# A change to a kernel

A Trainium2 kernel in raw Bass. Each change is traced through the code before it is run; then its result is given, and at the end why.

## The inputs

From the reference program:

~~~python
kernel_name = 'mk_decoder_preln_d1_seqx_r2_c53a22'
~~~

The reference program's inputs, by name, type and shape:

~~~text
x: float32 [8, 224, 512]
ctx_1024: float32 [8, 750, 512]
mask_BxS2_bk0: bool [8, 750]
L0_attn_qkv_w: float32 [768, 512]
L0_attn_qkv_alpha: float32 [768, 1]
L0_attn_bias_q: float32 [1, 16, 1, 1]
L0_attn_bias_k: float32 [1, 16, 1, 1]
L0_attn_q_alpha: float32 [1, 16, 1, 1]
L0_attn_q_zp: float32 [1, 16, 1, 1]
L0_attn_k_alpha: float32 [1, 16, 1, 1]
L0_attn_k_zp: float32 [1, 16, 1, 1]
L0_attn_v_alpha: float32 [1, 16, 1, 1]
L0_attn_v_zp: float32 [1, 16, 1, 1]
L0_attn_attn_alpha: float32 [1, 16, 1, 1]
L0_attn_attn_zp: float32 [1, 16, 1, 1]
L0_attn_proj_w: float32 [512, 256]
L0_attn_proj_b: float32 [512]
L0_attn_proj_alpha: float32 [512, 1]
L0_xattn_Wq: float32 [512, 32]
L0_xattn_bq: float32 [32]
L0_xattn_Wk: float32 [512, 32]
L0_xattn_bk: float32 [32]
L0_xattn_Wv: float32 [512, 32]
L0_xattn_bv: float32 [32]
L0_xattn_Wout: float32 [512, 512]
L0_xattn_bout: float32 [512]
L0_ffn_gamma: float32 [512]
L0_ffn_beta: float32 [512]
L0_ffn_Wr: float32 [512, 8]
L0_ffn_br: float32 [8]
L0_ffn_W1: float32 [8, 512, 2048]
L0_ffn_b1: float32 [8, 2048]
L0_ffn_W2: float32 [8, 2048, 512]
L0_ffn_b2: float32 [8, 512]
~~~

## The kernel

This version passes the check below. Parts that the changes do not touch are left out, as marked.

~~~python
from contextlib import ExitStack
import concourse.bass as bass
from concourse import mybir
F32 = mybir.dt.float32
F16 = mybir.dt.float16
BF16 = mybir.dt.bfloat16
I32 = mybir.dt.int32
U32 = mybir.dt.uint32
U8 = mybir.dt.uint8
ALU = mybir.AluOpType
ACT = mybir.ActivationFunctionType
AX = mybir.AxisListType
# ... lines 13 to 18 left out
class Uses:
    def __init__(self, order):
        self.bank, self.nth, self.per_batch = {}, {}, {}
# ... lines 22 to 25 left out
    def before(self, name, n):
        return n * self.per_batch[self.bank[name]] + self.nth[name]
    def upto(self, name, n):
        return n * self.per_batch[self.bank[name]] + self.nth[name] + 1
def decoder_layer(nc, A, out, scr):
    BATCH, SEQ, DIM = A["x"].shape
# ... lines 32 to 36 left out
    PT = SEQ // 2
    TILES = BATCH * 2
# ... lines 39 to 44 left out
    EXPERTS, _, FF = A["W1"].shape
    SCALE = float(HD) ** -0.5
    INV_SQRT_DIM = float(DIM) ** -0.5
    assert PT == 112 and KT == 125 and DIM == 512 and HD == 16 and XD == 32 and EXPERTS == 8
    SLOT = 128
# ... lines 50 to 55 stand in the diff
    NSTAGE = 2
    EACH = 2
    ATT = 16
    STEPS = ATT + 8
# ... lines 60 to 68 left out
    EARLY = EACH * (BATCH - 2)
# ... lines 70 to 85 left out
    U = Uses(order)
    with ExitStack() as ctx:
        def sb(name, shape, dt):
            return ctx.enter_context(nc.sbuf_tensor(name, shape, dt))
        def sem(name):
            return ctx.enter_context(nc.semaphore(name))
        B = [ctx.enter_context(nc.psum_tensor(f"bank{i}", [128, 512], F32)) for i in range(8)]
        filled = [sem(f"filled{i}") for i in range(8)]
        drained = [sem(f"drained{i}") for i in range(8)]
        ident = sb("ident", [128, 128], F32)
        ident16 = sb("ident16", [128, 128], F16)
        ones16 = sb("ones16", [128, 128], F16)
        onesf = sb("onesf", [128, 128], F32)
        tri16 = sb("tri16", [128, 128], F16)
# ... lines 100 to 137 left out
        wr = sb("wr", [128, C4, EXPERTS], F32)
        mask8 = sb("mask8", [BATCH * KC, KT], U8)
# ... lines 140 to 150 stand in the diff
            def take(self, parts, n, dt=F32):
                words = n if dt in (F32, I32, U32) else (n + 1) // 2
                t = self.whole[0:parts, self.at:self.at + words]
                self.at += words
                assert self.at <= self.whole.shape[1], self.at
                return t if dt == F32 else t.bitcast(dt)
        lent = Region(w_exp[:, 1].rearrange("p a f n -> p (a f n)").bitcast(F32))
# ... lines 158 to 173 left out
        own = Region(work[:, :])
# ... lines 175 to 178 left out
        xs = own.take(PT, 4 * DIM, F16).rearrange("p (j c) -> p j c", j=2)
        ptb = own.take(PT, PRING * 4 * PT, F16).rearrange("p (r k h t) -> p r k h t", r=PRING, k=2, h=2)
        late = Region(w_exp[:, 0, 0, EARLY:FC].rearrange("p f n -> p (f n)").bitcast(F32))
        E2 = late.take(128, KC * SEQ).rearrange("p (k t) -> p k t", k=KC)
        late = Region(w_exp[:, 0, 1, EARLY:FC].rearrange("p f n -> p (f n)").bitcast(F32))
        def tokens_last(region):
            return region.take(128, 2 * SEQ, F16).rearrange("p (o t) -> p o t", o=2)
        def tokens_first(region):
            return region.take(PT, 2 * CH, F16).rearrange("p (j c) -> p j c", j=2)
# ... lines 188 to 193 stand in the diff
        zq = own.take(XD, SEQ)
        qnat = own.take(PT, 2 * XD).rearrange("p (j d) -> p j d", j=2)
# ... lines 196 to 228 left out
        ffn = Region(work[:, :])
        xg = ffn.take(128, 2 * DIM, F16)
        xgT = ffn.take(128, 8 * 128, F16).rearrange("p (c t) -> p c t", c=8)
        h32 = ffn.take(128, 2 * 512).rearrange("p (r n) -> p r n", r=2)
# ... lines 233 to 252 stand in the diff
        y1 = fin.take(PT, NOUT * DIM).rearrange("p (r c) -> p r c", r=NOUT)
        rs = fin.take(PT, NOUT * DIM).rearrange("p (r c) -> p r c", r=NOUT)
        oo = fin.take(PT, NOUT * DIM).rearrange("p (r c) -> p r c", r=NOUT)
        crow = fin.take(2 * EXPERTS, DIM)
        coefT = stage[0:2 * EXPERTS].rearrange("p s n -> p (s n)")[:, 0:TILES * PT].rearrange("p (t n) -> p t n", t=TILES)
# ... lines 258 to 268 stand in the diff
        prep_v = sem("prep_v")
        prep_p = sem("prep_p")
# ... lines 271 to 291 left out
        res_ready = sem("res_ready")
        xn4_ready = sem("xn4_ready")
# ... lines 294 to 313 stand in the diff
        xT_ready = sem("xT_ready")
        h_filled = sem("h_filled")
# ... lines 316 to 325 stand in the diff
        res_loaded = [sem(f"res_loaded{r}") for r in range(NOUT)]
# ... lines 327 to 348 stand in the diff
        w2_all = A["W2"].rearrange("e (f p) m -> p e f m", p=128)
        places = [stage[:, k, :] for k in range(NSTAGE)] + more_stage
        def load_piece(sp, e, f, k):
            sp.dma_start(places[k][:, 0:C4 * 128].rearrange("p (e f c m) -> p e f c m", e=1, f=1, c=C4),
                         w1_all[:, bass.ds(e, 1), bass.ds(f, 1)]).then_inc(piece_loaded[k], 16)
            sp.dma_start(places[k][:, C4 * 128:PIECE].unsqueeze(1).unsqueeze(1),
                         w2_all[:, bass.ds(e, 1), bass.ds(f, 1)]).then_inc(piece_loaded[k], 16)
# ... lines 356 to 362 left out
        def wait_apart(eng, *waits):
            waits = [(s, eng.to_reg(value)) for s, value in waits]
            eng.wait_ge(loaded, LOADED)
            for s, value in waits:
                eng.wait_ge(s, value)
# ... lines 368 to 394 left out
        LOADED = 16 * len(loads)
        def splits(n):
# ... lines 397 to 424 stand in the diff
                with nc.allow_non_contiguous_dma(reason="small parameter vectors"):
                    sp.dma_start(dst, src).then_inc(loaded, 16)
            def load_x(n):
                sp.dma_start(x_in.unsqueeze(1), x_rows[:, bass.ds(n, 1)]).then_inc(x_loaded, 16)
            def load_ctx(n):
                sp.dma_start(ctx_in.unsqueeze(1), ctx_rows[:, bass.ds(n, 1)]).then_inc(ctx_loaded, 16)
            def load_residual(n):
                sp.dma_start(xpb.unsqueeze(1), x_rows[:, bass.ds(n, 1)]).then_inc(xr_loaded, 16)
# ... lines 433 to 444 stand in the diff
                if more:
                    last = ("ctxT", KC - 1)
                    sp.wait_ge(filled[U.bank[last]], U.upto(last, n))
                    load_ctx(n + 1)
                if more_x:
                    sp.wait_ge(normed[0], n + 2)
# ... lines 451 to 456 stand in the diff
            load_x(0)
# ... lines 458 to 473 stand in the diff
            sp.wait_ge(picked, BATCH)
# ... lines 475 to 487 stand in the diff
                        sp.wait_ge(split_done, e * FC + i * RING + k - (RING - 1))
                        load_piece(sp, e, i * RING + k, k)
            wait_apart(sp, (y_stored, 16 * first_tile(sp, EXPERTS)))
            sp.dma_start(crow[EXPERTS:2 * EXPERTS, :], A["b2"]).then_inc(b2_loaded, 16)
            with sp.Fori(0, TILES // NOUT) as i:
                for r in range(NOUT):
                    sp.wait_ge(c_drained, NOUT * i)
                    sp.dma_start(rs[:, r:r + 1], res_all[:, bass.ds(NOUT * i + r, 1)]).then_inc(res_loaded[r], 16)
                for r in range(NOUT):
                    sp.wait_ge(c_drained, NOUT * i + r + 1)
                    sp.dma_start(out_all[:, bass.ds(NOUT * i + r, 1)], oo[:, r:r + 1]).then_inc(out_stored[r], 16)
            for r in range(NOUT):
                sp.wait_ge(out_stored[r], 16 * TILES // NOUT)
        @block.gpsimd
        def _(pool):
            g = nc.gpsimd
            g.memset(ident[:, :], 0.0).then_inc(consts, 1)
            g.memset(sel32[:, :], 0.0).then_inc(consts, 1)
            g.memset(ones16[:, :], 1.0).then_inc(consts, 1)
            g.memset(onesf[:, :], 1.0).then_inc(consts, 1)
            g.memset(tri16[:, :], 1.0).then_inc(consts, 1)
            g.memset(heads_of[:, :, :], 1.0).then_inc(consts, 1)
            g.memset(powm[:, :], -0.5).then_inc(consts, 1)
            g.memset(nmagic[:, :], -MAGIC).then_inc(consts, 1)
            g.memset(powh[:, :], 0.5).then_inc(consts, 1)
            g.memset(kneg[:, :], 0.0).then_inc(consts, 1)
# ... lines 514 to 521 stand in the diff
            g.affine_select(out=tri16[:, :], in_=tri16[:, :], compare_op=ALU.is_ge, fill=0.0, base=-1,
# ... lines 523 to 537 stand in the diff
                g.tensor_scalar(ve[:, k], mv[:, k, :, 1], EPS_LN, None, ALU.add).then_inc(eps_added[k], 1)
                pool.wait_ge(eps_added[k], n + 1)
                g.tensor_tensor(rstd[:, k], ve[:, k], powm[0:PT, :], ALU.pow).then_inc(rstd_ready[k], 1)
            def split_piece(w, e, f):
                k = f % RING
                before = EARLY // NSTAGE if k < NSTAGE else 0
                i = before + e * (FC // RING) + f // RING - EARLY // RING
                wait_apart(pool, (piece_loaded[k], 32 * i + 32))
                g.tensor_scalar(w[:, 0, f, :], places[k], 1.0, 0.0, ALU.mult, ALU.add).then_inc(high_done, 1)
                wait_apart(pool, (high_done, e * FC + f + 1))
                g.tensor_tensor(w[:, 1, f, :], places[k], w[:, 0, f, :], ALU.subtract).then_inc(split_done, 1)
            def project(q, n, b):
                if q == LN_AT:
                    rstd_of(0, n)
            def context(q, n, b):
                pass
            def early(q, n, b):
# ... lines 555 to 566 left out
            def late(q, n, b):
# ... lines 568 to 578 left out
            def cross(q, n, b):
# ... lines 580 to 586 left out
                if q == 6:
                    pool.wait_ge(drained[U.bank["var"]], U.upto("var", n))
# ... lines 589 to 593 left out
                if q in SPLIT_AT and splits(n):
                    k = SPLIT_AT[q]
                    f = bass.ds(EACH * n + k, 1)
# ... lines 597 to 613 stand in the diff
                for f in range(FC):
                    split_piece(w_exp[:, place], e, f)
            split_expert(1, 1, True)
# ... lines 617 to 622 stand in the diff
            for i in range(TILES):
                r = i % NOUT
                if i >= NOUT:
                    pool.wait_ge(c_drained, i - NOUT + 1)
                for k, y in ((0, y0), (1, y1)):
                    g.indirect_dma_start(y[:, r], None, scr["y"],
                                         bass.IndirectOffsetOnAxis(ap=pos[:, i, k:k + 1], axis=0)).then_inc(y_gathered[r], 16)
        @block.scalar
        def _(act):
# ... lines 632 to 634 left out
            def open_(u, n):
                act.wait_ge(filled[U.bank[u]], U.upto(u, n))
                return B[U.bank[u]]
            def copy_out(u, n, dst, src):
                act.wait_ge(filled[U.bank[u]], U.upto(u, n))
                s.activation(dst, src, ACT.Copy).then_inc(drained[U.bank[u]], 1)
            def project(q, n, b):
# ... lines 642 to 655 left out
            def context(q, n, b):
# ... lines 657 to 667 left out
            def early(q, n, b):
                if 4 <= q < ATT + 4 and q % 2 == 0:
                    u = ("pt", q - 4)
                    if q - 4 >= PRING:
                        act.wait_ge(av_done, n * ATT + q - 4 - PRING + 1)
                    bank = open_(u, n)
                    s.activation(ptb[:, (q - 4) % PRING].rearrange("p k h t -> p (k h t)"), bank[0:PT, 0:4 * PT],
                                 ACT.Identity, bias=nmagic[0:PT, 0:1]).then_inc(drained[U.bank[u]], 1)
                if q in (14, 22):
                    copy_out(("oT", q // 8 - 1), n, oT, B[3][:, 0:2 * PT].rearrange("p (c t) -> p c t", c=2))
            def late(q, n, b):
                if q < ATT:
                    u = ("s", q)
                    act.wait_ge(nb_ready, n * ATT + q + 1)
                    if q >= PRING:
                        act.wait_ge(affine_done, n * ATT + q - PRING + 1)
                    bank = open_(u, n)
                    for h in range(2):
                        H = 2 * (q % 8) + h
                        last = s.activation(Eb[0:PT, q % PRING, h], bank[0:PT, h * SEQ:(h + 1) * SEQ], ACT.Exp,
                                            bias=nb[:, q, h:h + 1], scale=cH[:, H:H + 1],
                                            accum_out=sums[:, q, h:h + 1])
                    last.then_inc(drained[U.bank[u]], 1)
# ... lines 691 to 698 stand in the diff
                if q == 2:
                    copy_out(("x2T", 0), n, x2T[:, :, 0:PT], B[5][:, 0:4 * PT].rearrange("p (c t) -> p c t", c=C4))
                if q == 4:
                    bank = open_("q2", n)
                    s.activation(q2, bank[0:XD, 0:SEQ], ACT.Identity, bias=bq2[:, 0:1]).then_inc(drained[5], 1)
                if q == 8:
                    copy_out("qn", n, qn, B[5][0:XD, 0:SEQ])
                if 9 <= q < 12:
                    a = q - 9
                    bank = open_(("st", a), n)
                    for k in (2 * a, 2 * a + 1):
                        last = s.activation(E2[0:KT, k], bank[0:KT, k % 2 * SEQ:(k % 2 + 1) * SEQ], ACT.Exp,
                                            bias=mbias[:, bass.ds(n * KC + k, 1)])
                    last.then_inc(drained[5], 1)
                if q == 13:
# ... lines 714 to 720 stand in the diff
                if q == 23:
                    act.wait_ge(mlg_ready, n + 1)
                    for j in range(2):
# ... lines 724 to 734 stand in the diff
            with act.Fori(0, EXPERTS) as e:
                with act.Fori(first_tile(act, e), first_tile(act, e + 1)) as i:
# ... lines 737 to 746 left out
                    act.dma_start(y_all[:, bass.ds(i, 1)], ysb.unsqueeze(1)).then_inc(y_stored, 16)
            tiles = first_tile(act, EXPERTS)
            wait_apart(act, (y_stored, 16 * tiles), (xg_loaded, 16 * tiles + 32))
# ... lines 750 to 754 left out
        def _(pe):
# ... lines 756 to 783 left out
            def project(q, n, b):
# ... lines 785 to 809 left out
            def context(q, n, b):
# ... lines 811 to 837 left out
            def early(q, n, b):
                pass
            def late(q, n, b):
# ... lines 841 to 850 left out
                if 3 <= q < ATT + 3:
                    bank = open_(("pt", q - 3), n)
                    pe.wait_ge(p_ready, n * ATT + q - 3 + 1)
# ... lines 854 to 858 left out
                if 4 <= q < ATT + 4:
                    r = q - 4
                    if r == 0:
# ... lines 862 to 867 stand in the diff
                        H = 2 * (r % 8) + h
# ... lines 869 to 879 left out
                if q in (13, 21):
                    j = q // 8 - 1
                    pe.wait_ge(drained[4], U.upto(("o", j), n))
# ... lines 883 to 886 left out
                if q in (14, 22):
                    j = q // 8 - 1
                    bank = open_(("pj", j), n)
                    pe.wait_ge(drained[3], U.upto(("oT", j), n))
# ... lines 891 to 893 left out
            def cross(q, n, b):
# ... lines 895 to 954 left out
                if q == 21:
                    bank = open_("lg", n)
                    for j in range(2):
                        for c in range(C4):
# ... lines 959 to 977 stand in the diff
                for place in range(2):
                    e, w = 2 * m + place, w_exp[:, place]
                    wait_apart(pe, (split_done, e * FC + FC))
                    with pe.Fori(first_tile(pe, e), first_tile(pe, e + 1)) as i:
# ... lines 982 to 1012 left out
        def _(dve):
            v = nc.vector
            class Chain:
                def __init__(self, s, n, per_batch):
                    self.s, self.base, self.k = s, n * per_batch, 0
                def __call__(self, ins, plain=False):
                    self.k += 1
                    ins.then_inc(self.s, 1)
                    if plain:
                        wait_apart(dve, (self.s, self.base + self.k))
                    else:
                        dve.wait_ge(self.s, self.base + self.k)
            prep = sem("prep_chain")
            chained = [0]
            def link(ins):
                chained[0] += 1
                ins.then_inc(prep, 1)
                dve.wait_ge(prep, chained[0])
# ... lines 1031 to 1093 left out
            chains = {}
            def project(q, n, b):
# ... lines 1096 to 1126 left out
            def context(q, n, b):
# ... lines 1128 to 1138 left out
            def early(q, n, b):
# ... lines 1140 to 1164 left out
            def late(q, n, b):
# ... lines 1166 to 1179 left out
            def cross(q, n, b):
# ... lines 1181 to 1243 left out
                if q == 22:
                    v.tensor_tensor(lg, open_("lg", n)[0:PT, 0:2 * EXPERTS].rearrange("p (j e) -> p j e", j=2),
                                    brb[:, :].unsqueeze(1).to_broadcast([PT, 2, EXPERTS]), ALU.add).then_inc(drained[5], 1)
                    dve.wait_ge(drained[5], U.upto("lg", n))
                    v.tensor_reduce(mlg, lg, AX.X, ALU.max, negate=True).then_inc(mlg_ready, 1)
                if q == 23:
# ... lines 1250 to 1261 left out
                    v.tensor_copy(score[:, bass.ds(2 * n, 2), :], top8[:, :, 0:2])
                    for j in range(2):
                        for k in range(2):
                            last = v.tensor_scalar(pick[:, bass.ds(2 * n + j, 1), k, :], iota8[:, :].unsqueeze(1),
# ... lines 1266 to 1272 stand in the diff
                ins.then_inc(route, 1)
                if plain:
# ... lines 1275 to 1307 stand in the diff
            for step in (1, 2, 4):
# ... lines 1309 to 1327 stand in the diff
            dve.wait_ge(routed, 1)
            drain_xT(0)
            with dve.Fori(0, first_tile(dve, EXPERTS)) as i:
                for g in range(4):
# ... lines 1332 to 1337 left out
                    v.tensor_tensor(hTl[:, fs], h, hTh[:, fs], ALU.subtract).then_inc(hs_ready, 1)
# ... lines 1339 to 1364 left out
def kernel(**inputs):
# ... lines 1366 to 1371 left out
    for short, name in _INS.items():
        a = _np.ascontiguousarray(inputs[name])
        arrays[f"in_{short}_dram"] = a
        args[short] = nc.dram_tensor(f"in_{short}_dram", a.shape, _mybir.dt.from_np(a.dtype), kind="ExternalInput").ap()
    batch, seq, dim = args["x"].shape
    tokens = batch * seq
# ... lines 1378 to 1385 stand in the diff
    out = nc.dram_tensor("out_0_dram", (tokens, dim), _mybir.dt.float32, kind="ExternalOutput").ap()
    decoder_layer(nc, args, out, scr)
    r = _run(nc, [arrays], core_ids=[0])
    return r.results[0]["out_0_dram"].reshape(batch, seq, dim)
~~~

## The check

Each version is built for the chip and then run in the instruction-level simulator with its race detector on. The run must end, and the outputs must be finite and agree with the reference within bounds. A version can fail by a data race, a semaphore race, a deadlock, NaN or inf, wrong values, a read of memory that it has not written, or a refusal by the build. The simulator fills memory that was never written with NaN and refuses most reads of bytes that still belong to an earlier tile. The race detector takes semaphore waits and drains, with what follows from them, as order. Queue order serves between TensorE's matmuls and transposes, except in the row-tile case below; on another engine it does not order a compute instruction's write after an earlier compute instruction's read, whatever the distance. It also counts as data races, when nothing orders them, two engines on one PSUM bank and 32-partition quadrant, reads included; two matmuls from different row tiles of one tiling mode into one bank and quadrant; and two Pool instructions in which different Q7 cores both read or both write the same 16 partitions, the cores being counted from each operand's start partition. A wait on an engine's compute instruction covers its earlier compute instructions. Most reads of SBUF or PSUM bytes last written under another tensor's name are refused, padding included.

## Change 1, to the kernel above

~~~diff
--- before.py
+++ after.py
@@ -50,6 +50,10 @@
     PICKS = 2 * BATCH * SEQ
     FFN_TILES = PICKS // SLOT + EXPERTS
     FEWEST_TILES = PICKS // SLOT + 1
+    SLICE = 240
+    CAP = BATCH * SLICE
+    CAP_TILES = CAP // SLOT
+    assert SLICE > SEQ and CAP % SLOT == 0
     FC = FF // 128
     PIECE = C4 * 128 + DIM
     RING = 4
@@ -140,11 +144,11 @@
         maskf = sb("maskf", [BATCH * KC, KT], F32)
         mbias = sb("mbias", [KT, BATCH * KC], F32)
         w_exp = sb("w_exp", [128, 2, 2, FC, PIECE], F16)
-        zeros16 = w_exp[:, 0, 0, 0, :]
+        zeros16 = sb("zeros16", [128, 2 * DIM], F16)
         stage = sb("stage", [128, NSTAGE, PIECE], F32)
         pick = sb("pick", [PT, TILES, 2, EXPERTS], F32)
         score = sb("score", [PT, TILES, 2], F32)
-        WORK_WORDS = 9220
+        WORK_WORDS = 9290
         class Region:
             def __init__(self, whole):
                 self.whole, self.at = whole, 0
@@ -188,6 +192,10 @@
         qes, qos, kTs, vTs = [[tokens_last(r) for r in (own, late)] for _ in range(4)]
         vNs, vzs = [[tokens_first(r) for r in (own, late)] for _ in range(2)]
         covC = own.take(XD, XD)
+        marks = own.take(PT, 2 * EXPERTS, F16).rearrange("p (j e) -> p j e", j=2)
+        slot = own.take(PT, 2 * EXPERTS).rearrange("p (j e) -> p j e", j=2)
+        prod = own.take(PT, 4 * EXPERTS).rearrange("p (j k e) -> p j k e", j=2, k=2)
+        place_now = own.take(PT, 4, U32).rearrange("p (j k) -> p j k", j=2)
         ksum = own.take(2 * XD, 2)
         kshift = own.take(2 * XD, 1)
         q2 = own.take(XD, SEQ)
@@ -233,20 +241,22 @@
         hTh = ffn.take(128, FC * 128, F16).rearrange("p (f t) -> p f t", f=FC)
         hTl = ffn.take(128, FC * 128, F16).rearrange("p (f t) -> p f t", f=FC)
         ysb = ffn.take(128, DIM)
-        marks = ffn.take(PT, TILES * EXPERTS, F16)
-        cum = [ffn.take(PT, TILES * EXPERTS).rearrange("p (t e) -> p t e", t=TILES) for _ in range(2)]
-        cnt = ffn.take(PT, TILES * EXPERTS).rearrange("p (t e) -> p t e", t=TILES)
-        slot_of = ffn.take(PT, TILES * EXPERTS).rearrange("p (t e) -> p t e", t=TILES)
-        prod = ffn.take(PT, TILES * 2 * EXPERTS).rearrange("p (t k e) -> p t k e", t=TILES, k=2)
-        posf = ffn.take(PT, TILES * 2).rearrange("p (t k) -> p t k", t=TILES)
+        more_stage = [ffn.take(128, PIECE) for _ in range(RING - NSTAGE)]
+        allp = ffn.take(PT, TILES * 2 * EXPERTS).rearrange("p (t k e) -> p t k e", t=TILES, k=2)
+        posy = ffn.take(PT, TILES * 2).rearrange("p (t k) -> p t k", t=TILES)
+        total = ffn.take(PT, EXPERTS)
         tot_i = ffn.take(PT, EXPERTS, I32)
         tl = ffn.take(PT, EXPERTS)
         ends = [ffn.take(PT, EXPERTS) for _ in range(2)]
         base = ffn.take(PT, EXPERTS)
-        base_row = ffn.take(PT, EXPERTS)
+        shift = ffn.take(PT, EXPERTS)
         zsel = ffn.take(EXPERTS, EXPERTS)
         zsum = ffn.take(EXPERTS, 1)
-        more_stage = [ffn.take(128, PIECE) for _ in range(RING - NSTAGE)]
+        NTAB = FFN_TILES + 2
+        tile_no = ffn.take(1, NTAB * EXPERTS).rearrange("p (t e) -> p t e", e=EXPERTS)
+        past = ffn.take(1, NTAB * EXPERTS).rearrange("p (t e) -> p t e", e=EXPERTS)
+        skip = ffn.take(1, EXPERTS)
+        tile_f = ffn.take(1, NTAB)
         NOUT = 4
         fin = Region(work[:, :])
         y0 = fin.take(PT, NOUT * DIM).rearrange("p (r c) -> p r c", r=NOUT)
@@ -258,11 +268,14 @@
         coef = sb("coef", [PT, TILES, 2 * EXPERTS], F32)
         ssum = sb("ssum", [PT, TILES], F32)
         pos = sb("pos", [PT, TILES, 2], U32)
+        posf = sb("posf", [PT, TILES, 2], F32)
+        taken = sb("taken", [PT, EXPERTS], F32)
+        first_place = sb("first_place", [PT, EXPERTS], F32)
+        xg_tile = sb("xg_tile", [1, FFN_TILES + 2], I32)
         zero_at = sb("zero_at", [EXPERTS, 1], U32)
         tile_tab = sb("tile_tab", [1, EXPERTS + 1], I32)
         b1raw = sb("b1raw", [128, 128], F32)
         b1T = sb("b1T", [128, EXPERTS * FC], F32)
-        xs_back = lent.whole[0:PT, 0:TILES * DIM].bitcast(F16).rearrange("p (t c) -> p t c", t=TILES)
         print("left", nc.sbuf_bytes_remaining, own.at, ffn.at, fin.at, lent.at, raw_at, q_at, prep.at)
         loaded = sem("loaded")
         consts = sem("consts")
@@ -294,20 +307,23 @@
         xsh_ready = sem("xsh_ready")
         xs_ready = sem("xs_ready")
         res_stored = sem("res_stored")
-        xs_stored = sem("xs_stored")
         mlg_ready = sem("mlg_ready")
         pe_ready = sem("pe_ready")
         picked = sem("picked")
         va = sem("va")
         vb = sem("vb")
         xr_loaded = sem("xr_loaded")
-        zero_filled = sem("zero_filled")
+        zero_filled = [sem(f"zero_filled{b}") for b in range(2)]
+        y_zeroed = sem("y_zeroed")
+        batch_marked = sem("batch_marked")
+        place_filled = sem("place_filled")
+        place_drained = sem("place_drained")
+        vp = sem("vp")
+        placed = sem("placed")
         piece_loaded = [sem(f"piece_loaded{k}") for k in range(RING)]
         high_done = sem("high_done")
         split_done = sem("split_done")
-        marked = sem("marked")
         routed = sem("routed")
-        back_loaded = sem("back_loaded")
         scattered = sem("scattered")
         xg_loaded = sem("xg_loaded")
         xT_filled = sem("xT_filled")
@@ -316,10 +332,12 @@
         relu_done = sem("relu_done")
         hh_ready = sem("hh_ready")
         hs_ready = sem("hs_ready")
+        y_placed = sem("y_placed")
         y_filled = sem("y_filled")
         y_drained = sem("y_drained")
         y_stored = sem("y_stored")
         crow_loaded = sem("crow_loaded")
+        numbered = sem("numbered")
         b2_loaded = sem("b2_loaded")
         coef_filled = sem("coef_filled")
         coefT_ready = sem("coefT_ready")
@@ -327,22 +345,20 @@
         y_gathered = [sem(f"y_gathered{r}") for r in range(NOUT)]
         c_filled = sem("c_filled")
         c_drained = sem("c_drained")
-        route_filled = sem("route_filled")
         route = sem("route")
         out_stored = [sem(f"out_stored{r}") for r in range(NOUT)]
         vc = sem("vc")
         vx = sem("vx")
-        VA_STEPS, VB_STEPS, VC_STEPS, VX_STEPS = 3, 2 * ATT, 12, 1
+        VA_STEPS, VB_STEPS, VC_STEPS, VX_STEPS, VP_STEPS = 3, 2 * ATT, 12, 1, 3
         PREP_V = 5
-        CONSTS = 24
+        CONSTS = 26
         block = ctx.enter_context(nc.Block())
         x_rows = A["x"].rearrange("b (j p) c -> p b j c", p=PT)
         ctx_rows = A["ctx"].rearrange("b (k p) c -> p b k c", p=KT)
         res_rows = scr["res"].rearrange("(b j p) c -> p b j c", p=PT, j=2)
-        xs_rows = scr["xs"].rearrange("(b j p) c -> p b j c", p=PT, j=2)
-        xs_all = scr["xs"].rearrange("(t p) c -> p t c", p=PT)
         res_all = scr["res"].rearrange("(t p) c -> p t c", p=PT)
         out_all = out.rearrange("(t p) c -> p t c", p=PT)
+        xg_slices = scr["xg"].rearrange("(e b h p) c -> p e (b h) c", e=EXPERTS, b=BATCH, h=2)
         xg_all = scr["xg"].rearrange("(t p) c -> p t c", p=SLOT)
         y_all = scr["y"].rearrange("(t p) c -> p t c", p=SLOT)
         w1_all = A["W1"].rearrange("e (c p) (f m) -> p e f c m", p=128, m=128)
@@ -397,28 +413,35 @@
             return not isinstance(n, int) or n < BATCH - 2
         def first_tile(eng, e):
             return eng.value_load(tile_tab[0:1, bass.ds(e, 1)], min_val=0, max_val=FFN_TILES)
-        def pipeline(eng, early, late, context, cross, project):
-            def batch(n, b, first=False, last=False):
+        def pipeline(eng, early, late, context, cross, place, project):
+            def batch(n, b, cross_too=True, place_too=True, last=False):
                 for q in range(STEPS + 1):
                     if q < STEPS:
                         early(q, n, b)
                     if q > 0:
                         context(q - 1, n, b)
-                        if not first:
+                        if cross_too:
                             cross(q - 1, n - 1, 1 - b)
+                        if place_too:
+                            place(q - 1, n - 2, b)
                         if not last:
                             project(q - 1, n + 1, 1 - b)
                     if q < STEPS:
                         late(q, n, b)
             for q in range(STEPS):
                 project(q, 0, 0)
-            batch(0, 0, first=True)
-            with eng.Fori(0, (BATCH - 2) // 2) as m:
+            batch(0, 0, cross_too=False, place_too=False)
+            batch(1, 1, place_too=False)
+            with eng.Fori(1, BATCH // 2 - 1) as m:
+                batch(2 * m, 0)
                 batch(2 * m + 1, 1)
-                batch(2 * m + 2, 0)
+            batch(BATCH - 2, 0)
             batch(BATCH - 1, 1, last=True)
             for q in range(STEPS):
+                place(q, BATCH - 2, 0)
                 cross(q, BATCH - 1, 1)
+            for q in range(STEPS):
+                place(q, BATCH - 1, 1)
         @block.sync
         def _(sp):
             for k, (dst, src) in enumerate(loads):
@@ -433,12 +456,16 @@
             def store_batch(n, b):
                 sp.wait_ge(res_ready, n + 1)
                 sp.dma_start(res_rows[:, bass.ds(n, 1)], x1s[b].unsqueeze(1)).then_inc(res_stored, 16)
-                sp.wait_ge(xs_ready, n + 1)
-                sp.dma_start(xs_rows[:, bass.ds(n, 1)], xs.unsqueeze(1)).then_inc(xs_stored, 16)
             def load_early(i):
                 for k in range(EACH):
                     sp.wait_ge(split_done, i)
                     load_piece(sp, 0, i + k, k)
+            def fill_zeros(n, b):
+                if not (isinstance(n, int) and n == 0):
+                    sp.wait_ge(scattered, 64 * (n - 1))
+                for h in range(2):
+                    sp.dma_start(xg_slices[:, :, bass.ds(2 * n + h, 1), :].rearrange("p e u c -> p (e u) c"),
+                                 zeros16[0:SLICE // 2, :].unsqueeze(1).to_broadcast([SLICE // 2, EXPERTS, 2 * DIM])).then_inc(zero_filled[b], 16)
             def batch(n, b, more_x=True, more=True, before=True):
                 if before and more:
                     load_early(EACH * (n - 1))
@@ -451,6 +478,7 @@
                     load_x(n + 2)
                 if before:
                     store_batch(n - 1, 1 - b)
+                fill_zeros(n, b)
                 if more:
                     sp.wait_ge(x1_ready, 2 * (n + 1))
                     load_residual(n + 1)
@@ -458,16 +486,15 @@
             load_ctx(0)
             load_residual(0)
             sp.wait_ge(consts, CONSTS)
-            sp.dma_start(xg_all, zeros16.unsqueeze(1).to_broadcast([SLOT, FFN_TILES + 2, 2 * DIM])).then_inc(zero_filled, 16)
-            sp.dma_start(y_all[:, FEWEST_TILES:], zeros16.bitcast(F32).unsqueeze(1).to_broadcast(
-                [SLOT, FFN_TILES - FEWEST_TILES, DIM])).then_inc(zero_filled, 16)
+            sp.dma_start(y_all[:, FEWEST_TILES:], zeros16[:, :].bitcast(F32).unsqueeze(1).to_broadcast(
+                [SLOT, FFN_TILES - FEWEST_TILES, DIM])).then_inc(y_zeroed, 16)
             sp.wait_ge(normed[0], 1)
             load_x(1)
             batch(0, 0, before=False)
-            with sp.Fori(0, (BATCH - 4) // 2) as m:
+            batch(1, 1)
+            with sp.Fori(1, BATCH // 2 - 1) as m:
+                batch(2 * m, 0)
                 batch(2 * m + 1, 1)
-                batch(2 * m + 2, 0)
-            batch(BATCH - 3, 1)
             batch(BATCH - 2, 0, more_x=False)
             batch(BATCH - 1, 1, more_x=False, more=False)
             store_batch(BATCH - 1, 1)
@@ -475,13 +502,9 @@
             for f in range(EARLY, FC):
                 sp.wait_ge(split_done, EARLY)
                 if f % RING >= NSTAGE:
-                    sp.wait_ge(res_stored, 16 * BATCH)
-                    sp.wait_ge(xs_stored, 16 * BATCH)
+                    sp.wait_ge(scattered, 64 * BATCH)
                 load_piece(sp, 0, f, f % RING)
             sp.wait_ge(res_stored, 16 * BATCH)
-            sp.wait_ge(xs_stored, 16 * BATCH)
-            sp.wait_ge(picked, BATCH)
-            sp.dma_start(xs_back, xs_all).then_inc(back_loaded, 16)
             with sp.Fori(1, EXPERTS) as e:
                 with sp.Fori(0, FC // RING) as i:
                     for k in range(RING):
@@ -514,8 +537,12 @@
             g.memset(kvN[:, :, 2 * XD:2 * XD + 1], 1.0).then_inc(consts, 1)
             g.iota(iota8[:, :], pattern=[[1, EXPERTS]], base=0, channel_multiplier=0,
                    allow_small_or_imprecise_dtypes=True).then_inc(consts, 1)
+            g.iota(first_place[:, :], pattern=[[CAP, EXPERTS]], base=1, channel_multiplier=0,
+                   allow_small_or_imprecise_dtypes=True).then_inc(consts, 1)
+            g.iota(taken[:, :], pattern=[[CAP, EXPERTS]], base=1, channel_multiplier=0,
+                   allow_small_or_imprecise_dtypes=True).then_inc(consts, 1)
             g.iota(parity_i[:, :], pattern=[[1, 1]], base=0, channel_multiplier=1).then_inc(consts, 1)
-            pool.wait_ge(consts, 13)
+            pool.wait_ge(consts, 15)
             g.memset(kneg[0:XD, :], -1.0 / CTX).then_inc(consts, 1)
             g.affine_select(out=ident[:, :], in_=ident[:, :], compare_op=ALU.not_equal, fill=1.0, base=0,
                             pattern=[[-1, 128]], channel_multiplier=1).then_inc(consts, 1)
@@ -523,15 +550,15 @@
                             pattern=[[1, 128]], channel_multiplier=-1).then_inc(consts, 1)
             g.affine_select(out=heads_of[:, :, :], in_=heads_of[:, :, :], compare_op=ALU.is_ge, fill=0.0,
                             base=0, pattern=[[128, 2], [1, 128]], channel_multiplier=-HD).then_inc(consts, 1)
-            pool.wait_ge(consts, 17)
+            pool.wait_ge(consts, 19)
             g.affine_select(out=heads_of[:, :, :], in_=heads_of[:, :, :], compare_op=ALU.is_ge, fill=0.0,
                             base=HD - 1, pattern=[[-128, 2], [-1, 128]], channel_multiplier=HD).then_inc(consts, 1)
             for a in range(128 // XD):
                 g.affine_select(out=sel32[:, :], in_=sel32[:, :], compare_op=ALU.not_equal, fill=1.0,
                                 base=-XD * a, pattern=[[-1, XD]], channel_multiplier=1).then_inc(consts, 1)
-                pool.wait_ge(consts, 19 + a)
+                pool.wait_ge(consts, 21 + a)
             g.tensor_copy(ident16[:, :], ident[:, :]).then_inc(consts, 1)
-            g.memset(zeros16, 0.0).then_inc(consts, 1)
+            g.memset(zeros16[:, :], 0.0).then_inc(consts, 1)
             pool.wait_ge(loaded, LOADED)
             def rstd_of(k, n):
                 wait_apart(pool, (stats[k], n + 1))
@@ -597,17 +624,19 @@
                     wait_apart(pool, (high_done, EACH * n + k + 1))
                     g.tensor_tensor(w_exp[:, 0, 1, f, :], stage[:, k:k + 1, :], w_exp[:, 0, 0, f, :],
                                     ALU.subtract).then_inc(split_done, 1)
-            pipeline(pool, early, late, context, cross, project)
+            def place(q, n, b):
+                if q == 5:
+                    wait_apart(pool, (placed, n + 1), (zero_filled[b], 16 * (n - b) + 32), (xs_ready, n + 1))
+                    for j in range(2):
+                        for k in range(2):
+                            g.indirect_dma_start(scr["xg"], bass.IndirectOffsetOnAxis(ap=place_now[:, j, k:k + 1], axis=0),
+                                                 xs[:, j], None).then_inc(scattered, 16)
+            pipeline(pool, early, late, context, cross, place, project)
             for i in range(EARLY, FC):
                 split_piece(w_exp[:, 0], 0, i)
-            pool.wait_ge(zero_filled, 32)
-            pool.wait_ge(back_loaded, 16)
-            pool.wait_ge(routed, 1)
-            for i in range(TILES):
-                for k in range(2):
-                    g.indirect_dma_start(scr["xg"], bass.IndirectOffsetOnAxis(ap=pos[:, i, k:k + 1], axis=0),
-                                         xs_back[:, i], None).then_inc(scattered, 16)
-            pool.wait_ge(scattered, 32 * TILES)
+            pool.wait_ge(placed, BATCH)
+            g.iota(tile_no, pattern=[[1, FFN_TILES + 2], [0, EXPERTS]], base=0, channel_multiplier=0,
+                   allow_small_or_imprecise_dtypes=True).then_inc(numbered, 1)
             def split_expert(e, place, first):
                 if not first:
                     wait_apart(pool, (y_filled, first_tile(pool, e - 1)))
@@ -617,6 +646,8 @@
             with pool.Fori(1, EXPERTS // 2) as m:
                 for place in range(2):
                     split_expert(2 * m + place, place, False)
+            pool.wait_ge(y_zeroed, 16)
+            pool.wait_ge(y_placed, 1)
             wait_apart(pool, (y_stored, 16 * first_tile(pool, EXPERTS)))
             g.indirect_dma_start(crow[0:EXPERTS, :], None, scr["y"],
                                  bass.IndirectOffsetOnAxis(ap=zero_at[:, :], axis=0)).then_inc(crow_loaded, 16)
@@ -691,8 +722,6 @@
             def cross(q, n, b):
                 if q in SPLIT_AT and splits(n):
                     k = SPLIT_AT[q]
-                    if k == 0:
-                        act.wait_ge(zero_filled, 32)
                     act.wait_ge(piece_loaded[k], 32 * (n + 1))
                     s.activation(w_exp[:, 0, 0, bass.ds(EACH * n + k, 1), :], stage[:, k:k + 1, :], ACT.Copy)\
                         .then_inc(high_done, 1)
@@ -714,7 +743,7 @@
                     copy_out("hT", n, hdT, B[5][0:XD, 0:SEQ])
                 if q == 19:
                     copy_out(("x4T", 0), n, x2T[:, :, 0:PT], B[5][:, 0:4 * PT].rearrange("p (c t) -> p c t", c=C4))
-                    act.wait_ge(xs_stored, 16 * n)
+                    act.wait_ge(scattered, 64 * n)
                     for j in range(2):
                         last = s.activation(xs[:, j, 0:DIM], x2n[:, j], ACT.Copy)
                     last.then_inc(xsh_ready, 1)
@@ -724,11 +753,16 @@
                         last = s.activation(pe8[:, j], lg[:, j], ACT.Exp, bias=mlg[:, j:j + 1],
                                             accum_out=psum8[:, j:j + 1])
                     last.then_inc(pe_ready, 1)
-            pipeline(act, early, late, context, cross, project)
-            act.wait_ge(scattered, 32 * TILES)
-            act.wait_ge(zero_filled, 32)
+            def place(q, n, b):
+                pass
+            pipeline(act, early, late, context, cross, place, project)
+            act.wait_ge(routed, 1)
+            act.wait_ge(scattered, 64 * BATCH)
+            for b in range(2):
+                act.wait_ge(zero_filled[b], 16 * BATCH)
             def load_xg(i):
-                act.dma_start(xg.unsqueeze(1), xg_all[:, bass.ds(i, 1)]).then_inc(xg_loaded, 16)
+                at = act.value_load(xg_tile[0:1, bass.ds(i, 1)], min_val=0, max_val=EXPERTS * CAP_TILES - 1)
+                act.dma_start(xg.unsqueeze(1), xg_all[:, bass.ds(at, 1)]).then_inc(xg_loaded, 16)
             load_xg(0)
             act.wait_ge(xT_filled, 1)
             load_xg(1)
@@ -862,6 +896,8 @@
                         pe.wait_ge(drained[7], U.upto("vN", n))
                     if r % 8 == 0:
                         open_(("o", r // 8), n)
+                    if r == 0 and not (isinstance(n, int) and n < 2):
+                        pe.wait_ge(place_drained, n - 1)
                     u = ("pt", r)
                     pe.wait_ge(drained[U.bank[u]], U.upto(u, n))
                     for h in range(2):
@@ -959,19 +995,30 @@
                             last = t.matmul(bank[0:PT, j * EXPERTS:(j + 1) * EXPERTS], x2T[:, c, j * PT:(j + 1) * PT], wr[:, c, :],
                                             start=(c == 0), stop=(c == C4 - 1))
                     close(last, "lg")
-            pipeline(pe, early, late, context, cross, project)
-            pe.wait_ge(picked, BATCH)
-            pe.wait_ge(marked, 1)
-            for i in range(8):
-                pe.wait_ge(drained[i], BATCH * U.per_batch[i])
-            t.matmul(B[0][0:PT, 0:TILES * EXPERTS], ones16[0:PT, 0:PT], marks, start=True, stop=True)
-            t.matmul(B[1][0:PT, 0:TILES * EXPERTS], tri16[0:PT, 0:PT], marks, start=True, stop=True).then_inc(route_filled, 1)
+            def place(q, n, b):
+                if q == 1:
+                    pe.wait_ge(batch_marked, n + 1)
+                    if isinstance(n, int) and n >= BATCH - 2:
+                        pe.wait_ge(drained[4], 2 * BATCH)
+                    else:
+                        pe.wait_ge(drained[4], U.before(("o", 0), n + 2))
+                    for j in range(2):
+                        for i in range(j + 1):
+                            t.matmul(B[4][0:PT, 8 * j:8 * j + 8], (tri16 if i == j else ones16)[0:PT, 0:PT], marks[:, i],
+                                     start=(i == 0), stop=(i == j))
+                    for i in range(2):
+                        last = t.matmul(B[4][0:PT, 16:24], ones16[0:PT, 0:PT], marks[:, i], start=(i == 0), stop=(i == 1))
+                    last.then_inc(place_filled, 1)
+            pipeline(pe, early, late, context, cross, place, project)
             def transpose_xg(i):
                 pe.wait_ge(xg_loaded, 16 * (i + 1))
                 pe.wait_ge(xT_ready, i)
                 for c in range(8):
                     last = t.transpose(B[4][:, :].bitcast(F16)[:, c * 128:(c + 1) * 128], xg[:, c * 128:(c + 1) * 128], ident16[:, :])
                 last.then_inc(xT_filled, 1)
+            for i in range(8):
+                pe.wait_ge(drained[i], BATCH * U.per_batch[i])
+            pe.wait_ge(place_drained, BATCH)
             pe.wait_ge(routed, 1)
             transpose_xg(0)
             with pe.Fori(0, EXPERTS // 2) as m:
@@ -1266,7 +1313,28 @@
                                                    idxf[:, j, k:k + 1], None, ALU.is_equal)
                     last.then_inc(picked, 1)
                     assert link.k == VC_STEPS, link.k
-            pipeline(dve, early, late, context, cross, project)
+            def place(q, n, b):
+                if q == 0:
+                    chains["vp"] = Chain(vp, n, VP_STEPS)
+                    two = pick[:, bass.ds(2 * n, 2)]
+                    dve.wait_ge(picked, n + 1)
+                    v.tensor_tensor(marks, two[:, :, 0, :], two[:, :, 1, :], ALU.add).then_inc(batch_marked, 1)
+                link = chains["vp"]
+                if q == 2:
+                    wait_apart(dve, (place_filled, n + 1))
+                    link(v.tensor_tensor(slot, B[4][0:PT, 0:16].rearrange("p (j e) -> p j e", j=2),
+                                         taken[:, :].unsqueeze(1).to_broadcast([PT, 2, EXPERTS]), ALU.add))
+                    v.tensor_tensor(taken[:, :], taken[:, :], B[4][0:PT, 16:24], ALU.add).then_inc(place_drained, 1)
+                if q == 3:
+                    two = pick[:, bass.ds(2 * n, 2)]
+                    for k in range(2):
+                        last = v.tensor_tensor(prod[:, :, k], two[:, :, k, :], slot, ALU.mult)
+                    link(last)
+                    link(v.tensor_reduce(posf[:, bass.ds(2 * n, 2), :], prod, AX.X, ALU.add))
+                    wait_apart(dve, (scattered, 64 * n))
+                    v.tensor_copy(place_now, posf[:, bass.ds(2 * n, 2), :]).then_inc(placed, 1)
+                    assert link.k == VP_STEPS, link.k
+            pipeline(dve, early, late, context, cross, place, project)
             routing = [0]
             def link(ins, plain=False):
                 routing[0] += 1
@@ -1275,33 +1343,11 @@
                     wait_apart(dve, (route, routing[0]))
                 else:
                     dve.wait_ge(route, routing[0])
-            dve.wait_ge(picked, BATCH)
-            dve.wait_ge(xs_stored, 16 * BATCH)
+            dve.wait_ge(place_drained, BATCH)
+            dve.wait_ge(placed, BATCH)
             dve.wait_ge(res_stored, 16 * BATCH)
-            m3 = marks.rearrange("p (t e) -> p t e", t=TILES)
-            v.tensor_tensor(m3, pick[:, :, 0, :], pick[:, :, 1, :], ALU.add).then_inc(marked, 1)
-            link(v.tensor_tensor(ssum[:, :], score[:, :, 0], score[:, :, 1], ALU.add))
-            for k in range(2):
-                last = v.tensor_tensor(prod[:, :, k], pick[:, :, k, :], score[:, :, k:k + 1].to_broadcast([PT, TILES, EXPERTS]), ALU.mult)
-            link(last)
-            both = ssum[:, :].unsqueeze(2).to_broadcast([PT, TILES, EXPERTS])
-            v.tensor_copy(coef[:, :, EXPERTS:], both)
-            link(v.tensor_tensor(coef[:, :, 0:EXPERTS], both, prod[:, :, 0], ALU.subtract))
-            link(v.tensor_tensor(coef[:, :, 0:EXPERTS], coef[:, :, 0:EXPERTS], prod[:, :, 1], ALU.subtract))
-            dve.wait_ge(route_filled, 1)
-            counts = B[0][0:PT, 0:TILES * EXPERTS].rearrange("p (t e) -> p t e", t=TILES)
-            before = B[1][0:PT, 0:TILES * EXPERTS].rearrange("p (t e) -> p t e", t=TILES)
-            v.tensor_copy(cnt, counts)
-            link(v.tensor_copy(cum[0], counts))
-            a, b = cum
-            step = 1
-            while step < TILES:
-                v.tensor_copy(b[:, 0:step], a[:, 0:step])
-                link(v.tensor_tensor(b[:, step:], a[:, step:], a[:, 0:TILES - step], ALU.add))
-                a, b, step = b, a, 2 * step
-            link(v.tensor_tensor(slot_of, a, before, ALU.add))
-            v.tensor_tensor(slot_of, slot_of, cnt, ALU.subtract)
-            link(v.tensor_scalar(tot_i, a[:, TILES - 1], float(SLOT), None, ALU.add))
+            link(v.tensor_tensor(total, taken[:, :], first_place[:, :], ALU.subtract))
+            link(v.tensor_scalar(tot_i, total, float(SLOT), None, ALU.add))
             link(v.tensor_scalar(tot_i, tot_i, SLOT.bit_length() - 1, None, ALU.logical_shift_right))
             link(v.tensor_copy(tl, tot_i))
             a, b = tl, ends[0]
@@ -1309,19 +1355,35 @@
                 v.tensor_copy(b[:, 0:step], a[:, 0:step])
                 link(v.tensor_tensor(b[:, step:], a[:, step:], a[:, 0:EXPERTS - step], ALU.add))
                 a, b = b, (ends[1] if b is ends[0] else ends[0])
-            link(v.tensor_tensor(base, a, tl, ALU.subtract))
+            last_tile = a
+            dve.wait_ge(numbered, 1)
             v.memset(tile_tab[0:1, 0:1], 0)
-            v.tensor_copy(tile_tab[0:1, 1:], a[0:1, :])
-            link(v.tensor_scalar(base_row, base, float(SLOT), 1.0, ALU.mult, ALU.add))
+            v.tensor_copy(tile_tab[0:1, 1:], last_tile[0:1, :])
+            v.tensor_tensor(base, last_tile, tl, ALU.subtract)
+            v.tensor_scalar(skip, tl[0:1], -1.0, float(CAP_TILES), ALU.mult, ALU.add)
+            link(v.tensor_tensor(past, tile_no, last_tile[0:1].unsqueeze(1).to_broadcast([1, FFN_TILES + 2, EXPERTS]), ALU.is_ge))
+            link(v.tensor_tensor(past, past, skip.unsqueeze(1).to_broadcast([1, FFN_TILES + 2, EXPERTS]), ALU.mult))
+            link(v.tensor_reduce(tile_f, past, AX.X, ALU.add))
+            link(v.tensor_tensor(tile_f, tile_f, tile_no[:, :, 0], ALU.add))
+            v.tensor_scalar(xg_tile[:, :], tile_f, float(EXPERTS * CAP_TILES - 1), None, ALU.min).then_inc(routed, 1)
             v.tensor_tensor(zsel, base[0:EXPERTS], ident[0:EXPERTS, 0:EXPERTS], ALU.mult)
-            link(v.tensor_tensor(slot_of, slot_of, base_row.unsqueeze(1).to_broadcast([PT, TILES, EXPERTS]), ALU.add))
+            link(v.tensor_scalar(shift, base, float(SLOT), 1.0, ALU.mult, ALU.add))
             v.tensor_reduce(zsum, zsel, AX.X, ALU.add)
+            link(v.tensor_tensor(shift, shift, first_place[:, :], ALU.subtract))
+            v.tensor_scalar(zero_at[:, :], zsum, float(SLOT), None, ALU.mult)
             for k in range(2):
-                last = v.tensor_tensor(prod[:, :, k], pick[:, :, k, :], slot_of, ALU.mult)
+                last = v.tensor_tensor(allp[:, :, k], pick[:, :, k, :], shift.unsqueeze(1).to_broadcast([PT, TILES, EXPERTS]), ALU.mult)
             link(last)
-            v.tensor_scalar(zero_at[:, :], zsum, float(SLOT), None, ALU.mult)
-            link(v.tensor_reduce(posf, prod, AX.X, ALU.add))
-            v.tensor_copy(pos[:, :, :], posf).then_inc(routed, 1)
+            link(v.tensor_reduce(posy, allp, AX.X, ALU.add))
+            v.tensor_tensor(pos[:, :, :], posy, posf[:, :, :], ALU.add).then_inc(y_placed, 1)
+            link(v.tensor_tensor(ssum[:, :], score[:, :, 0], score[:, :, 1], ALU.add))
+            for k in range(2):
+                last = v.tensor_tensor(allp[:, :, k], pick[:, :, k, :], score[:, :, k:k + 1].to_broadcast([PT, TILES, EXPERTS]), ALU.mult)
+            link(last)
+            both = ssum[:, :].unsqueeze(2).to_broadcast([PT, TILES, EXPERTS])
+            v.tensor_copy(coef[:, :, EXPERTS:], both)
+            link(v.tensor_tensor(coef[:, :, 0:EXPERTS], both, allp[:, :, 0], ALU.subtract))
+            link(v.tensor_tensor(coef[:, :, 0:EXPERTS], coef[:, :, 0:EXPERTS], allp[:, :, 1], ALU.subtract))
             def drain_xT(i):
                 dve.wait_ge(xT_filled, i + 1)
                 v.tensor_copy(xgT, B[4][:, :].bitcast(F16).rearrange("p (c t) -> p c t", c=8)).then_inc(xT_ready, 1)
@@ -1378,8 +1440,7 @@
     slots = 2 * tokens + 128 * args["W1"].shape[0]
     scratch = {
         "res": ((tokens, dim), _mybir.dt.float32),
-        "xs": ((tokens, 2 * dim), _mybir.dt.float16),
-        "xg": ((slots + 256, 2 * dim), _mybir.dt.float16),
+        "xg": ((8 * 8 * 240, 2 * dim), _mybir.dt.float16),
         "y": ((slots, dim), _mybir.dt.float32),
     }
     scr = {k: nc.dram_tensor(f"scr_{k}", shape, dt, kind="Internal").ap() for k, (shape, dt) in scratch.items()}
~~~

### Trace

1. The diff, hunk by hunk.
 - a: constants SLICE 240, CAP 1920, CAP_TILES 15.
 - b: `zeros16` gets its own SBUF tensor; WORK_WORDS 9220 to 9290.
 - c: `marks`, `slot`, `prod`, `place_now` enter `own`.
 - d: `ffn` reordered: `more_stage` moves up; `allp`, `posy`, `total`, `shift`, `tile_no`, `past`, `skip`, `tile_f` are new.
 - e: SBUF `posf`, `taken`, `first_place`, `xg_tile`; `xs_back` goes.
 - f: semaphores: `zero_filled` becomes a pair; the place set, `y_zeroed`, `y_placed`, `numbered` arrive; `xs_stored`, `marked`, `back_loaded`, `route_filled` go.
 - g: CONSTS 26; DRAM view `xg_slices`.
 - h: `pipeline` gains `place`, two batches behind.
 - i: SP drops the xs store, fills zeros per batch, changes the guard of `more_stage` loads.
 - j: Pool: two iotas, scatters in `place`, an iota of `tile_no`, waits changed before the expert splits.
 - k: ACT: guards on `xs`; `load_xg` looks up `xg_tile`.
 - l: PE: place matmuls in bank 4.
 - m: DVE: `place`, then a new routing tail.
 - n: DRAM `xg` is 15360 rows.

2. Shapes. BATCH = 8, SEQ = 224, TILES = 16, PICKS = 3584, FFN_TILES = 36. `xg` has 8*8*240 = 15360 rows = 120 tiles. The view (e b h p) with p = 120 covers 8*8*2*120 = 15360 rows. The source `zeros16[0:120]` broadcast over 8 matches 8 experts times one unit. Every row is zeroed over eight batches. The const count rises by two iotas, and the waits 15, 19, 21+a follow it.

3. Sizes in `ffn`, with FC = 16 from `b1raw` [128,128] (8*16 rows): 512+512+1024+1024+1024+512 = 4608 words before `more_stage`, which takes 2048, giving 6656. Then 256+32+56+9 = 7009, `tile_no` and `past` 304 each, 8+38: 7663, below 9290. `fin` is 4*4*512+512 = 8704. `own` grows by 8+16+32+4 = 60 words against 70 added. These fit. The growth in SBUF is about 2.6 KiB and the total cannot be formed.

4. Pipeline trips. batch(0) runs no place, batch(1) none, m = 1,2 gives batches 2 to 5 with places 0 to 3, batch(6) place 4, batch(7) place 5, then places 6 and 7 in the tail. Parity b of place n-2 equals that of n. All eight are covered once. SP makes the same walk 0, 1, 2..5, 6, 7, and `load_early` still runs for n = 1..6.

5. Can a fill overwrite scattered rows, or a scatter land on unfilled rows? Fill n covers offsets 240n to 240n+239 of each expert. Batch n-1 ends at most at 224n < 240n; batch n ends at 224(n+1) < 240(n+1). The Pool wait `(zero_filled[b], 16 * (n - b) + 32)`: n = 0 needs 32, n = 1 needs 32, n = 6 needs 128, and each same-parity batch adds 32. The other parity was waited for one place earlier. Fill n waits `scattered` 64*(n-1), so fill n+2 cannot precede the Pool wait for n. The pair of semaphores is sound.

6. `xs` is a single buffer. ACT writes it at cross q 19 for batch n after `scattered >= 64 * n`. In pipeline batch n+1, place n-1 ran at q 5, so 64*n is reachable. In the tail, cross 7 needs 448, and place 6 supplies it earlier in the same loop. No cycle, and the DMA reads are complete before the overwrite.

7. Bank 4. The PE waits `drained[4]` at U.before(("o",0), n+2) = 2(n+2), so all earlier "o" uses are out; the tail waits 16. Before r == 0 of batch n it waits `place_drained >= n - 1`, which place n-2 gives on DVE at q 2. The groups use columns 0:8, 8:16, 16:24 one after another; the Trainium skill (PSUM page) says `first_mm` clears bits only, so finished sums stay. tri16 is strictly upper, so `slot` gets the exclusive prefix. Closed by the `place_drained` wait.

8. DVE `place`. `slot` is linked before `taken` is rewritten, `prod` and `posf` are linked, giving VP_STEPS = 3. The rewritten `taken` is read one batch later, after the later `vp` waits that cover it. `place_now` is rewritten only after `scattered >= 64 * n`. `marks` is rewritten after `place_filled` was waited for. Each vector operation has at most one PSUM input.

9. Values. A tile t of expert e gets t plus the sum of 15 - tl over finished experts, which is 15e + (t - base). Prefetch indices reach at most 37, NTAB is 38, and `min` caps at 119. `tl` for count 1792 is 1920 >> 7 = 15. `pos` = posf + base*128 + 1 - (1920e + 1) = 128*base + 1 + index. The routing agrees with the old numbering.

10. `more_stage` loads now wait `scattered >= 64 * BATCH` in place of `res_stored` and `xs_stored`. The final scatter depends on `xs_ready`, `placed` and the zero fills, none of which is the completion of the last store of `x1s[1]`. Whether `x1s` lies in words 4608..6655 of `work` is in left-out lines, so this stays open. The same holds for the Pool iota of `tile_no` at words 7009..7312, issued after `placed` but not after `scattered` or `res_stored`.

11. Who reads `tile_tab`, and behind which wait? DVE writes it after `dve.wait_ge(numbered, 1)`, and the later `xg_tile` write increments `routed`. ACT has a new `act.wait_ge(routed, 1)`. PE has `pe.wait_ge(routed, 1)`, DVE the same. The last `first_tile` on SP comes after all pieces, whose `split_done` waits pass through Pool waits on `y_filled`, and PE had waited for `routed`.

12. Pool is left. The diff deletes `pool.wait_ge(routed, 1)` with the scatter block. After the pipeline Pool runs `split_piece` for f = 12..15, `pool.wait_ge(placed, BATCH)`, the iota with `numbered`, then `split_expert(1, 1, True)`. At m = 1, place = 0 it calls `split_expert(2, 0, False)`, which evaluates `first_tile(pool, e - 1)`: a load of `tile_tab[0:1, 1]` into a register before the `y_filled` wait. Does another wait order it after the DVE write?

13. Between the iota and that load Pool waits on `piece_loaded[k]` and its own `high_done`. The piece loads of expert 1 are issued by SP after `split_done` (Pool), `scattered` (DMAs from Pool) and `res_stored`. None follows a DVE instruction later than `placed`. The `numbered` edge runs from Pool to DVE, the wrong direction. The waits on `y_zeroed` and `y_placed` stand after the Fori. The load is thus unordered with `v.tensor_copy(tile_tab[0:1, 1:], last_tile[0:1, :])`.

14. Would the value be right? Pool has sixteen pieces of 1024 columns to split first, and DVE only short operations, so the data is probably there in time. A detector that takes only waits as order still sees a write on DVE and a read by Pool of the same bytes. Nothing printed closes it.

15. The remaining Pool reads: `zero_at` and `pos` follow `y_placed`, and `coef` readers are in left-out lines. The `y` tail is zeroed and waited for by `y_zeroed` before the gathers.

16. Weighing: the pipelined placement, slot arithmetic and buffer turns hold. The unordered load of `tile_tab` on Pool exists on every schedule and comes from a removed wait; the `x1s` overlap is only possible. The forecast is a data race, with the reservation that the detector must see a register load as a read.

Verdict before the run: it fails with a data race (chance of passing: 25 in 100).

### Result

The version failed with a data race.

~~~text
RaceCondition: Single-core race (core 0)
READ(tile_tab) without proper synchronization with prior op WRITE(tile_tab) which is DVE instruction #1500, but this READ is only synchronized with DVE instructions through #1488.
Prior Instruction I-10480 : DVE TensorCopy out=[dt.int32@tile_tab_set+1:[[9, 1], [1, 8]]] in=[dt.float32@work_set+6968:[[9290, 1], [1, 8]]] 
Current Instruction I-1901 :  PL TensorLoad out=[R[Pool_tmp_load_tile_tab_1892]] in=[dt.int32@tile_tab_set:R[Pool_tmp_1899][[9, 1], [1, 1]], dt.int32@tile_tab_set:R[Pool_tpb_base_hi][[9, 1], [1, 1]]] 
~~~

## Trying a fix

Steps 12 and 13 found it: Pool's TensorLoad I-1901 reads `tile_tab`, written by DVE #1500 (I-10480), while Pool is synchronized only through #1488. A wait on `routed` before Pool's Fori supplies the edge; SP inherits it through `split_done`, while ACT, PE and DVE already wait.

~~~diff
--- before.py
+++ after.py
@@ -644,4 +644,5 @@
                     split_piece(w_exp[:, place], e, f)
             split_expert(1, 1, True)
+            pool.wait_ge(routed, 1)
             with pool.Fori(1, EXPERTS // 2) as m:
                 for place in range(2):
~~~

The `routed` increment sits on the `xg_tile` write, after both writes of `tile_tab`, so the wait covers every later Pool load. DVE reaches it from `numbered`, `placed`, `place_drained` and `res_stored`, none of which needs a split of expert 2, so no cycle arises. The fault appeared after the `tile_no` iota, which speaks against its overlap being a race. Hidden faults in the final gathers or output buffers remain the risk, smaller than the likelihood of passing. Chance of passing: 83 in 100.

The patched version passed the check.

The run confirms that the missing edge was the reported fault and that no further fault showed behind it; the patched version was not run on a chip. The patch cures the race. It holds back no split of expert 1, while those of expert 2 and later follow the routing, an order that the first table load needs anyway. SP's edge through `split_done` passed without a wait of its own.

## Why change 1 failed

The check text gives the rule: two engines are ordered by waits and what follows from them. In the passing kernel, the wait on `routed` before Pool's scatters also protected the table loads in `split_expert`. The change deleted it with that block, and `numbered` orders Pool before DVE only.

On a chip the hazard is real: the Trainium skill's architecture page calls unsynchronised access by independent engines a real hazard. A stale entry could shorten the `y_filled` wait and let weights be overwritten in use. Timing makes the right value likely; not run.

The trace in hindsight. The forecast was right, and for the reported cause. Step 12 decided it by naming the deleted wait and the load that had relied on it; step 13 showed that no other printed edge helps. Step 11's closure for SP was thin: in the failing version it ran through a `y_filled` wait whose value comes from the table, so it gave an edge only when that value was above zero. In the patched version Pool waits for `routed` itself before the last `split_done` increments that SP waits for, so the edge holds whatever the value. Step 10 is false where it says that the iota of `tile_no` is not after `scattered`: Pool first splits pieces 14 and 15, whose loads SP issues only after `scattered >= 64 * BATCH`, and it waits for those loads on `piece_loaded`. No wait on the last `res_stored` itself stood before the iota. Step 10 rested on left-out lines for `x1s`; the patched version keeps the `more_stage` loads and the `tile_no` iota as they were, and the check accepted them. Step 16's reservation about register loads is settled: the message treats the Pool TensorLoad as a read. Step 3 took FC = 16 from the shape of `b1raw`, and the offset in `work` that the message gives for the copy's source agrees.

To carry over. When a block is moved or deleted together with its semaphore wait, list every later access that relied on the wait, on that engine and on engines ordered only through it, including register loads such as `value_load` of a table. Check that another wait still reaches past the instruction that writes it.
